# A change to a kernel

A Trainium2 kernel in raw Bass. Each change is traced through the code before it is run; then its result is given, and at the end why.

## The inputs

From the reference program:

~~~python
kernel_name = 'mk_prb_d1_jaxref_r4_11364c'
_drawn_inputs = setup_inputs
def setup_inputs(seed: int=0):
    np.random.seed(seed)
    _w = jnp.asarray
    def _L0_attn_setup():
        import jax, jax.numpy as jnp
        import numpy as np
        DIM = 256
        HEADS = 16
        HEAD_DIM = DIM // HEADS
        B, S = (4, 1024)
        key = jax.random.key(seed)
        ks = jax.random.split(key, 8)
        sc = 1.0 / np.sqrt(DIM)
        return {'x': jax.random.normal(ks[0], (B, S, DIM), dtype=jnp.float32), 'Wq': jax.random.normal(ks[1], (DIM, DIM), dtype=jnp.float32) * sc, 'Wk': jax.random.normal(ks[2], (DIM, DIM), dtype=jnp.float32) * sc, 'Wv': jax.random.normal(ks[3], (DIM, DIM), dtype=jnp.float32) * sc, 'Wp': jax.random.normal(ks[4], (DIM, DIM), dtype=jnp.float32) * sc, 'bp': jnp.zeros((DIM,), dtype=jnp.float32), 'conv_w': jax.random.normal(ks[5], (DIM, 3), dtype=jnp.float32) * (1.0 / np.sqrt(3.0)), 'conv_b': jnp.zeros((DIM,), dtype=jnp.float32)}
    _L0_attn_in = _L0_attn_setup()
    def _L0_ffn_setup():
        import jax, jax.numpy as jnp
        import numpy as np
        DIM = 256
        HIDDEN = 768
        SCALE = 1.0 / 127.0
        def _dequant(w_int, dtype):
            return w_int.astype(dtype) * jnp.asarray(SCALE, dtype)
        key = jax.random.key(seed)
        k_x, k_g, k_u, k_d = jax.random.split(key, 4)
        x = jax.random.normal(k_x, (4, 512, DIM), dtype=jnp.float32)
        w_gate = jax.random.randint(k_g, (HIDDEN, DIM), -127, 128, dtype=jnp.int32)
        w_up = jax.random.randint(k_u, (HIDDEN, DIM), -127, 128, dtype=jnp.int32)
        w_down = jax.random.randint(k_d, (DIM, HIDDEN), -127, 128, dtype=jnp.int32)
        return {'x': x, 'w_gate': w_gate, 'w_up': w_up, 'w_down': w_down}
    _L0_ffn_in = _L0_ffn_setup()
    _d = {'L0_attn_x': _L0_attn_in['x'], 'L0_attn_Wq': _L0_attn_in['Wq'], 'L0_attn_Wk': _L0_attn_in['Wk'], 'L0_attn_Wv': _L0_attn_in['Wv'], 'L0_attn_Wp': _L0_attn_in['Wp'], 'L0_attn_bp': _L0_attn_in['bp'], 'L0_attn_conv_w': _L0_attn_in['conv_w'], 'L0_attn_conv_b': _L0_attn_in['conv_b'], 'L0_ffn_w_gate': _L0_ffn_in['w_gate'], 'L0_ffn_w_up': _L0_ffn_in['w_up'], 'L0_ffn_w_down': _L0_ffn_in['w_down']}
    _x0 = _d['L0_attn_x']
    _d['L0_attn_x'] = jax.random.normal(jax.random.fold_in(jax.random.key(seed), 1), (8, 1024, 256), dtype=_x0.dtype)
    del _x0
    return _d
def setup_inputs(seed=0):
    import zlib
    import numpy as np
    out = dict(_drawn_inputs(seed))
    spreads = {'L0_attn_bp': (0.0, 2.0), 'L0_attn_conv_b': (0.0, 2.0)}
    factors = {'L0_attn_Wq': 64.0,
     'L0_attn_Wk': 64.0,
     'L0_attn_Wv': 64.0,
     'L0_attn_Wp': 8.0,
     'L0_attn_conv_w': 8.0}
    for name, (base, spread) in spreads.items():
        noise = np.random.default_rng([zlib.crc32(name.encode()), seed]).standard_normal(out[name].shape)
        drawn = base * np.exp(spread * noise) if base else spread * noise
        out[name] = jnp.asarray(drawn.astype(out[name].dtype))
    for name, factor in factors.items():
        out[name] = (out[name] * factor).astype(out[name].dtype)
    return out
~~~

## The kernel

This version passes the check below. Parts that the changes do not touch are left out, as marked.

~~~python
from contextlib import ExitStack
import concourse.bass as bass
from concourse import mybir
ALU = mybir.AluOpType
ACT = mybir.ActivationFunctionType
AX = mybir.AxisListType
F32 = mybir.dt.float32
F16 = mybir.dt.float16
I32 = mybir.dt.int32
P = 128
CHUNK = 512
TILES = CHUNK // P
PAIR = 2 * P
BANK = 512
HEADS = 16
# ... lines 16 to 21 stand in the diff
TINY = 2.0 ** -96
def build(nc, x, wqT, wkT, wvT, wpT, bp, conv_w, conv_b, wgT, wuT, wdT, out):
    NB, S, D = x.shape
    HID = wgT.shape[1]
    KT = D // P
    J = HID // P
    HPB = HEADS // KT
    HD = D // HEADS
    CB = S // CHUNK
    AW = P + HPB
    VW = P + 1
    assert CB == 2 and KT == 2 and TILES == 4 and KT * D == BANK and KT * PAIR == BANK
    x_v = x.rearrange("b (c i p) d -> (b c) p i d", c=CB, p=P)
    out_v = out.rearrange("b (c i p) d -> (b c) p i d", c=CB, p=P)
    def at(b, c, per_step, k):
        return b * (CB * per_step) + (c * per_step + k)
    with ExitStack() as ctx:
        def sb(name, shape, dt=F32):
            return ctx.enter_context(nc.sbuf_tensor(name, shape, dt))
        def sem(name):
            return ctx.enter_context(nc.semaphore(name))
        names = ["q", "k", "v", "p"]
        w_raw = {n: sb(f"w{n}_raw", [P, KT, D]) for n in names}
        ffn_raw = {n: sb(f"w{n}_int", [P, HID * D // P], I32) for n in "gud"}
        kv_w = [sb(f"kv_w{h}", [P, KT, 2 * D], F16) for h in "hl"]
        q_w = [sb(f"q_w{h}", [P, KT, D], F16) for h in "hl"]
        p_w = [sb(f"p_w{h}", [P, KT, D], F16) for h in "hl"]
        g_w = [sb(f"g_w{h}", [P, KT, HID], F16) for h in "hl"]
        u_w = [sb(f"u_w{h}", [P, KT, HID], F16) for h in "hl"]
        d_w = [sb(f"d_w{h}", [P, J, D], F16) for h in "hl"]
        cw_raw = sb("cw_raw", [P, KT, 3])
        cb_raw = sb("cb_raw", [P, KT])
        cw = sb("cw", [P, KT, 3])
        cb = sb("cb", [P, KT])
        bp_sb = sb("bp_sb", [P, D])
# ... lines 57 to 64 stand in the diff
        f_max = sb("f_max", [P, NF]); f_all = sb("f_all", [P, NF])
# ... lines 66 to 72 stand in the diff
        q_flip, k_flip = y_sc[:, 9:10], y_sc[:, 10:11]
        x_in = sb("x_in", [P, CB, TILES, D])
        bn_raw = sb("bn_raw", [P, CB, TILES, 6])
        ln_tmp = sb("ln_tmp", [P, 5, TILES])
        neg_mean = sb("neg_mean", [P, CB, TILES])
        var_eps = sb("var_eps", [P, CB, TILES])
        rstd = sb("rstd", [P, CB, TILES])
        xn = sb("xn", [P, TILES, D])
        xb = sb("xb", [P, CB, TILES, D])
# ... lines 82 to 84 left out
        k_neg = sb("k_neg", [P, 2, 2, D])
        k_exp = sb("k_exp", [P, 2, 2, D])
        k_relu = sb("k_relu", [P, 2, 2, D])
        k_sb = sb("k_sb", [P, TILES, D])
# ... lines 89 to 104 left out
        hl = sb("hl", [P, J, CHUNK], F16)
        res = sb("res", [P, CB, TILES, D])
        out_sb = sb("out_sb", [P, CB, TILES, D])
        ps = ctx.enter_context(nc.psum_tensor("ps", [P, 8, BANK], F32))
# ... lines 109 to 111 left out
        STATE = 6
        QKV = [RING[i % 3] for i in range(4)]
        YT = [RING[4 % 3], RING[5 % 3]]
        WP = [RING[6 % 3], RING[7 % 3]]
        XT = [RING[8 % 3], RING[9 % 3]]
        DOWN = [RING[10 % 3], RING[11 % 3]]
        def halves(bank):
            return ps[:, bank, :].rearrange("p (k n) -> p k n", k=2)
        w_in = {n: sem(f"w{n}_loaded") for n in ["q", "k", "v", "p", "g", "u", "d"]}
# ... lines 121 to 131 stand in the diff
        bn_seen, bn_merged, ln_ready = sem("bn_seen"), sem("bn_merged"), sem("ln_ready")
        bn_squared, bn_var = sem("bn_squared"), sem("bn_var")
        rstd_ready, xn_ready, xb_ready = sem("rstd_ready"), sem("xn_ready"), sem("xb_ready")
        xT_done, xT_ready, xl_ready = sem("xT_done"), sem("xT_ready"), sem("xl_ready")
        kv_done, k_parts, v_ready, k_ready = sem("kv_done"), sem("k_parts"), sem("v_ready"), sem("k_ready")
        acc_done, state_ready = sem("acc_done"), sem("state_ready")
        q_done, q_parts, q_ready = sem("q_done"), sem("q_parts"), sem("q_ready")
        k_flipped, q_flipped, q_read = sem("k_flipped"), sem("q_flipped"), sem("q_read")
        qkv_done, den_kept, den_inv, attn_ready = sem("qkv_done"), sem("den_kept"), sem("den_inv"), sem("attn_ready")
        yT_done, y_ready, yh_ready, yl_ready = sem("yT_done"), sem("y_ready"), sem("yh_ready"), sem("yl_ready")
        wp_done, out_ready = sem("wp_done"), sem("out_ready")
        gu_done, silu_ready, hid_ready = sem("gu_done"), sem("silu_ready"), sem("hid_ready")
        hh_ready, hl_ready, down_done, res_ready = sem("hh_ready"), sem("hl_ready"), sem("down_done"), sem("res_ready")
        mid_tap, left_tap, conv_done = sem("mid_tap"), sem("left_tap"), sem("conv_done")
# ... lines 146 to 153 left out
            step(NB - 1, 1, True, True, False)
            step(NB, 0, True, False, False)
            step(NB, 1, True, False, False)
# ... lines 157 to 164 stand in the diff
            for n, w in (("q", wqT), ("p", wpT)):
                sp.dma_start(w_raw[n][:, :, :], w.rearrange("(k p) n -> p k n", p=P)).then_inc(w_in[n], 16)
            sp.dma_start(bp_sb[:, :], bp.rearrange("(o n) -> o n", o=1).broadcast_to([P, D])).then_inc(small_in, 16)
            for n, w in (("g", wgT), ("u", wuT), ("d", wdT)):
                sp.dma_start(ffn_raw[n][:, :].rearrange("p (k n) -> p k n", n=w.shape[1]),
                             w.rearrange("(k p) n -> p k n", p=P)).then_inc(w_in[n], 16)
                if n == "g":
                    sp.dma_start(x_in[:, 1, :, :], x_v[1]).then_inc(x_loaded[1], 16)
            def step(b, c, attend, feed, ahead):
                if attend:
# ... lines 175 to 180 stand in the diff
            for c in range(CB):
# ... lines 182 to 201 stand in the diff
            nc.gpsimd.memset(v_sb[:, :, :, P:VW], 1.0).then_inc(ones_made, 1)
            nc.gpsimd.memset(xT[:, 0, :, 0:1], 0.0).then_inc(ones_made, 1)
            nc.gpsimd.memset(xT[:, 1, :, CHUNK + 1:CHUNK + 2], 0.0).then_inc(ones_made, 1)
# ... lines 205 to 207 left out
            hm = head_mask[:, :].rearrange("p (h e) -> p h e", h=HPB)
            nc.gpsimd.affine_select(out=hm, in_=hm, compare_op=ALU.is_ge, fill=0.0, base=0,
                                    pattern=[[-HD, HPB], [0, HD]], channel_multiplier=1).then_inc(consts, 1)
# ... lines 211 to 227 stand in the diff
            def transposed(b, c, first):
                for p in range(2):
                    act.wait_ge(xT_done, at(b, c, 2, p + 1))
                    src = halves(XT[p])
                    if p == 0 and not (isinstance(b, int) and b == 0):
                        act.wait_ge(conv_done, at(b, c, KT, -KT))
                    nc.scalar.activation(xT[:, c, :, 1 + p * PAIR:1 + (p + 1) * PAIR], src, ACT.Copy)
                    if c == 1 and p == 0:
                        nc.scalar.activation(xT[:, 0, :, CHUNK + 1:CHUNK + 2], src[:, :, 0:1], ACT.Copy)
# ... lines 237 to 251 stand in the diff
                    pb, pc = (b, 0) if c == 1 else (b - 1, 1)
                    if k == 0:
                        if feed:
                            act.wait_ge(xT_ready, at(b, c, 2, 1))
                        if not (isinstance(pb, int) and pb == 0):
                            act.wait_ge(y_ready, at(pb - 1, pc, 2, 2))
                        elif pc == 0:
                            act.wait_ge(taps_made, 2)
                    nc.scalar.activation(local[:, k, pc * CHUNK:(pc + 1) * CHUNK], xT[:, pc, k, 1:1 + CHUNK],
                                         ACT.Identity, scale=cw[:, k, 1:2], bias=cb[:, k:k + 1]).then_inc(mid_tap, 1)
                convolve = past and not (isinstance(b, int) and b == NB and c == 1)
# ... lines 263 to 265 left out
                if feed:
                    for p in range(2):
# ... lines 268 to 271 left out
                        nc.scalar.activation(k_neg[:, p, :, :], ps[:, bank:bank + 2, 0:D], ACT.Relu,
                                             scale=k_flip).then_inc(k_flipped, 1)
                        nc.scalar.activation(k_relu[:, p, :, :], ps[:, bank:bank + 2, 0:D], ACT.Relu,
                                             scale=k_down)
# ... lines 276 to 279 left out
                        for i in range(2):
                            ins = nc.scalar.activation(v_sb[:, 2 * p + i, :, 0:P],
# ... lines 282 to 285 left out
                        nc.scalar.activation(k_exp[:, p, :, :], k_neg[:, p, :, :], ACT.Exp,
                                             scale=-1.0).then_inc(k_parts, 1)
# ... lines 288 to 294 left out
                def y_high(p):
                    cols = slice(p * PAIR, (p + 1) * PAIR)
                    act.wait_ge(y_ready, at(b - 1, c, 2, p + 1))
                    nc.scalar.activation(yh[:, :, cols], y[:, :, cols], ACT.Copy).then_inc(yh_ready, 1)
                def silu(j):
                    act.wait_ge(gu_done, at(b, c, J, j + 1))
                    if past or j >= 2:
                        act.wait_ge(hid_ready, at(b, c, J, j - 1))
                    nc.scalar.activation(act_g[:, j % 2, :], ps[:, gate_bank(j), :], ACT.Silu,
                                         scale=silu_in).then_inc(silu_ready, 1)
                def hidden_high(j):
                    act.wait_ge(hid_ready, at(b, c, J, j + 1))
                    if past and j == 0:
                        act.wait_ge(down_done, at(b, c - 1, 2, 2))
                    nc.scalar.activation(hh[:, j, :], hid[:, j % 2, :], ACT.Copy).then_inc(hh_ready, 1)
                if attend:
                    y_high(0)
                    y_high(1)
# ... lines 313 to 321 stand in the diff
                        if j >= 1:
                            hidden_high(j - 1)
                    hidden_high(J - 1)
# ... lines 325 to 329 left out
        def _(dve):
            def stats(b, c):
                dve.wait_ge(x_loaded[c], (b + 1) * 16)
                for i in range(TILES):
                    nc.vector.bn_stats(bn_raw[:, c, i, :], x_in[:, c, i, :]).then_inc(bn_seen, 1)
                even, odd = bn_raw[:, c, :, 0:3], bn_raw[:, c, :, 3:6]
                total, apart, spread, square, var = (ln_tmp[:, n, :] for n in range(5))
                dve.wait_ge(bn_seen, at(b, c, TILES, TILES))
# ... lines 338 to 342 left out
                nc.vector.scalar_tensor_tensor(out=square, in0=apart, scalar=0.25, in1=apart, op0=ALU.mult,
                                               op1=ALU.mult).then_inc(bn_squared, 1)
                dve.wait_ge(bn_squared, at(b, c, 1, 1))
                nc.vector.scalar_tensor_tensor(out=var, in0=spread, scalar=1.0 / D, in1=square, op0=ALU.mult,
                                               op1=ALU.add).then_inc(bn_var, 1)
                dve.wait_ge(bn_var, at(b, c, 1, 1))
                nc.vector.tensor_scalar(var_eps[:, c, :], var, EPS, X_UP ** -2,
                                        ALU.add, ALU.mult).then_inc(ln_ready, 1)
            def x_low(b, c):
                for p in range(2):
                    cols = slice(p * PAIR, (p + 1) * PAIR)
                    dve.wait_ge(xT_ready, at(b, c, 2, p + 1))
                    nc.vector.tensor_tensor(xl[:, c, :, cols], xT[:, c, :, 1 + p * PAIR:1 + (p + 1) * PAIR], xh[:, c, :, cols],
                                            ALU.subtract).then_inc(xl_ready, 1)
            ops = [0]
            def scale_op(ins):
                ops[0] += 1
# ... lines 360 to 430 stand in the diff
                def normalise(p):
                    tiles = (2 * p, 2 * p + 1)
                    src = {i: ps[:, QKV[i], 0:KT * AW].rearrange("p (k n) -> p k n", k=KT) for i in tiles}
                    for i in tiles:
                        dve.wait_ge(qkv_done, at(b - 1, c, TILES, i + 1))
                        nc.vector.tensor_scalar(den[:, i, :, :], src[i][:, :, P:AW], 1e-6, None,
                                                ALU.max).then_inc(den_kept, 1)
                    for i in tiles:
                        dve.wait_ge(den_kept, at(b - 1, c, TILES, i + 1))
                        nc.vector.reciprocal(rden[:, i, :, :], den[:, i, :, :]).then_inc(den_inv, 1)
                    for i in tiles:
                        dve.wait_ge(den_inv, at(b - 1, c, TILES, i + 1))
                        nc.vector.tensor_tensor(attn[:, i, :].rearrange("p (k h e) -> p k h e", k=KT, h=HPB),
                                                src[i][:, :, 0:P].rearrange("p k (h e) -> p k h e", h=HPB),
                                                rden[:, i, :, :].unsqueeze(3).broadcast_to([P, KT, HPB, HD]),
                                                ALU.mult).then_inc(attn_ready, 1)
# ... lines 447 to 480 left out
                def tap(k, side):
                    pb, pc = (b, 0) if c == 1 else (b - 1, 1)
                    done, before = (left_tap, mid_tap) if side == 0 else (conv_done, left_tap)
# ... lines 484 to 488 left out
                def put_state():
                    dve.wait_ge(acc_done, at(b, c, 2, 2))
                    acc = halves(STATE)
                    for k in range(KT):
                        nc.vector.tensor_tensor(state[:, k, 0:P], acc[:, k, 0:P], head_mask[:, :], ALU.mult)
                        ins = nc.vector.tensor_scalar(state[:, k, P:AW], head_mask[:, 0:P:HD],
                                                      acc[:, k, P:P + 1], None, ALU.mult)
                    ins.then_inc(state_ready, 1)
                def output(p):
                    dve.wait_ge(wp_done, at(b - 1, c, 2, p + 1))
                    if not (isinstance(b, int) and b == 1):
                        dve.wait_ge(out_stored[c], (b - 1) * 16)
                    nc.vector.scalar_tensor_tensor(out=out_sb[:, c, 2 * p:2 * p + 2, :], in0=halves(WP[p]),
                                                   scalar=y_down, in1=res[:, c, 2 * p:2 * p + 2, :],
                                                   op0=ALU.mult, op1=ALU.add).then_inc(out_ready, 1)
                convolve = past and not (isinstance(b, int) and b == NB and c == 1)
                if convolve:
                    tap(0, 0)
# ... lines 507 to 514 stand in the diff
                    normalise(1)
                if convolve:
# ... lines 517 to 524 stand in the diff
                if ahead:
                    stats(nb, ncx)
                if feed:
                    dve.wait_ge(q_parts, at(b, c, 1, 1))
                    nc.vector.tensor_tensor(q_sb[:, c, :, :], q_exp[:, :, :], q_relu[:, :, :],
                                            ALU.add).then_inc(q_ready, 1)
                if attend:
                    y_low(0)
# ... lines 533 to 538 stand in the diff
                        if j >= 1:
                            hidden_low(j - 1)
# ... lines 541 to 548 left out
                if feed:
                    hidden_low(J - 1)
                if ahead:
                    x_low(nb, ncx)
# ... lines 553 to 571 left out
        def _(pe):
            def transpose_x(b, c, attend, first):
                for p in range(2):
# ... lines 575 to 586 left out
                    for i in range(2):
                        for k in range(KT):
                            ins = nc.tensor.transpose(ps[:, XT[p], k * PAIR + i * P:k * PAIR + (i + 1) * P],
                                                      xn[:, 2 * p + i, k * P:(k + 1) * P], ident[:, :])
                    ins.then_inc(xT_done, 1)
            def three(dst, stat, mov):
                terms = [(0, 0), (1, 0), (0, 1)]
                for n, (s, m) in enumerate(terms):
                    for k in range(KT):
                        ins = nc.tensor.matmul(dst, stat(s, k), mov(m, k), start=(n == 0 and k == 0),
                                               stop=(n == len(terms) - 1 and k == KT - 1))
# ... lines 598 to 605 stand in the diff
                x2 = [xh, xl]
                y2 = [yh, yl]
                def project_kv(p):
                    pe.wait_ge(xl_ready, at(b, c, 2, p + 1))
                    if past:
                        pe.wait_ge(hid_ready, at(b, c - 1, J, J - p))
                    for i in range(2):
                        t = slice((2 * p + i) * P, (2 * p + i + 1) * P)
                        ins = three(ps[:, 2 * p + i, :], lambda s, k: x2[s][:, c, k, t], lambda m, k: kv_w[m][:, k, :])
                    ins.then_inc(kv_done, 1)
                def accumulate(p):
                    pe.wait_ge(k_ready, at(b, c, 2, p + 1))
                    pe.wait_ge(v_ready, at(b, c, 2, p + 1))
                    if c == 0 and p == 0 and not zero:
                        pe.wait_ge(state_ready, b)
                    for i in (2 * p, 2 * p + 1):
                        for k in range(KT):
                            ins = nc.tensor.matmul(ps[:, STATE, k * D:k * D + VW], k_sb[:, i, k * P:(k + 1) * P],
                                                   v_sb[:, i, k, :], start=(c == 0 and i == 0 and k == 0),
                                                   stop=(c == CB - 1 and i == TILES - 1), skip_group_check=True)
                    ins.then_inc(acc_done, 1)
# ... lines 627 to 633 stand in the diff
                    ins.then_inc(q_done, 1)
                def query(i):
# ... lines 636 to 652 left out
                    if i == 3:
                        pe.wait_ge(attn_ready, at(b - 1, c, TILES, 1))
                    for k in range(KT):
                        ins = nc.tensor.matmul(ps[:, QKV[i], k * AW:(k + 1) * AW], q_sb[:, c, k, i * P:(i + 1) * P],
                                               state[:, k, :], start=True, stop=True)
                    ins.then_inc(qkv_done, 1)
                def transpose_attn(p):
                    pe.wait_ge(attn_ready, at(b - 1, c, TILES, 2 * p + 2))
                    for i in range(2):
                        for k in range(KT):
                            ins = nc.tensor.transpose(ps[:, YT[p], k * PAIR + i * P:k * PAIR + (i + 1) * P],
# ... lines 664 to 669 stand in the diff
                        ins = three(ps[:, WP[p], i * D:(i + 1) * D], lambda s, k: y2[s][:, k, t],
                                    lambda m, k: p_w[m][:, k, :])
                    ins.then_inc(wp_done, 1)
                def gate_up(j):
# ... lines 674 to 677 left out
                    else:
                        pe.wait_ge(hid_ready, at(b, c, J, j - 1))
                    for n, w in enumerate((g_w, u_w)):
                        dst = ps[:, gate_bank(j) + n, :]
                        cols = slice(j * P, (j + 1) * P)
# ... lines 683 to 688 stand in the diff
                                                 xh[:, c, k, :], start=False, stop=False)
                    for n, w in enumerate((g_w, u_w)):
                        for k in range(KT):
                            ins = nc.tensor.matmul(ps[:, gate_bank(j) + n, :], w[0][:, k, j * P:(j + 1) * P],
                                                   xl[:, c, k, :], start=False, stop=(k == KT - 1))
                    ins.then_inc(gu_done, 1)
                def down(p):
                    if p == 0:
                        if attend:
                            pe.wait_ge(out_ready, at(b - 1, c, 2, 2))
                        elif past:
# ... lines 700 to 705 left out
                    def both(h, w, j, start=False, stop=False):
                        for i in range(2):
                            t = slice((2 * p + i) * P, (2 * p + i + 1) * P)
# ... lines 709 to 714 stand in the diff
                        both(hh, d_w[0], j, start=(j == 0))
                    with pe.If(wide_weights):
                        for j in range(J):
                            both(hh, d_w[1], j)
                    for j in range(J):
                        if p == 0:
                            pe.wait_ge(hl_ready, at(b, c, J, j + 1))
                        ins = both(hl, d_w[0], j, stop=(j == J - 1))
                    ins.then_inc(down_done, 1)
# ... lines 724 to 738 left out
                if feed:
                    accumulate(0)
# ... lines 741 to 749 stand in the diff
                if attend:
                    project_y(0)
                if feed:
                    for j in range(2, J):
# ... lines 754 to 762 left out
            flag = [None]
# ... lines 764 to 784 left out
~~~

## The check

Each version is built for the chip and then run in the instruction-level simulator with its race detector on. The run must end, and the outputs must be finite and agree with the reference within bounds. A version can fail by a data race, a semaphore race, a deadlock, NaN or inf, wrong values, a read of memory that it has not written, or a refusal by the build. The simulator fills memory that was never written with NaN and refuses most reads of bytes that still belong to an earlier tile.

## Change 1, to the kernel above

~~~diff
--- before.py
+++ after.py
@@ -16,6 +16,7 @@
 EPS = 1e-5
 FFN_SCALE = 1.0 / 127.0
 EXPONENT = 0x7F800000
+EXACT_INT = 2048.0
 X_UP = 2.0 ** 10
 W_UP = 2.0 ** 14
 H_DOWN = 2.0 ** -20
@@ -57,8 +58,9 @@
         ident = sb("ident", [P, P])
         head_mask = sb("head_mask", [P, P])
         half = sb("half", [P, TILES])
-        A_COLS = {"q": 0, "k": 1, "v": 2, "p": 3, "cw": 4, "cb": 5}
+        A_COLS = {"k": 0, "v": 1, "q": 2, "p": 3, "cw": 4, "cb": 5}
         F_COLS = {"g": 0, "u": 1, "d": 2}
+        EARLY = 2
         NA, NF = len(A_COLS), len(F_COLS)
         a_max = sb("a_max", [P, NA]); a_all = sb("a_all", [P, NA])
         a_pow = sb("a_pow", [P, NA]); a_up = sb("a_up", [P, NA])
@@ -66,7 +68,9 @@
         f_pow = sb("f_pow", [P, NF]); f_up = sb("f_up", [P, NF])
         y_sc = sb("y_sc", [P, 11])
         f_sc = sb("f_sc", [P, 6])
-        lo_max = sb("lo_max", [P, NF]); lo_one = sb("lo_one", [P, 1]); lo_all = sb("lo_all", [P, 1])
+        wide = sb("wide", [P, NF]); wide_any = sb("wide_any", [P, 1])
+        def a_col(of, name):
+            return of[:, A_COLS[name]:A_COLS[name] + 1]
         q_down, k_down = y_sc[:, 0:1], y_sc[:, 1:2]
         y_up, tap_up, attn_to_y, y_down = y_sc[:, 2:3], y_sc[:, 3:4], y_sc[:, 4:5], y_sc[:, 5:6]
         silu_in, h_mul, f_down = f_sc[:, 0:1], f_sc[:, 1:2], f_sc[:, 2:3]
@@ -121,11 +125,13 @@
         small_in = sem("small_loaded")
         consts = sem("consts_made")
         ones_made = sem("ones_made")
+        kv_maxed, kv_reduced, kv_scaled = sem("kv_maxed"), sem("kv_reduced"), sem("kv_scaled")
         a_maxed, a_reduced, a_scaled = sem("a_maxed"), sem("a_reduced"), sem("a_scaled")
         f_maxed, f_reduced, f_scaled = sem("f_maxed"), sem("f_reduced"), sem("f_scaled")
         small_op = sem("scale_steps")
-        w_hi, w_lo = sem("w_hi"), sem("w_lo")
-        lo_maxed, lo_reduced, lo_steps = sem("lo_maxed"), sem("lo_reduced"), sem("lo_steps")
+        kv_hi, kv_lo, qp_hi, qp_lo = sem("kv_hi"), sem("kv_lo"), sem("qp_hi"), sem("qp_lo")
+        ffn_hi, ffn_lo = sem("ffn_hi"), sem("ffn_lo")
+        wide_seen = sem("wide_seen")
         taps_made = sem("taps_made")
         x_loaded = [sem(f"x_loaded{c}") for c in range(CB)]
         out_stored = [sem(f"out_stored{c}") for c in range(CB)]
@@ -157,8 +163,6 @@
         @block.sync
         def _(sp):
             sp.dma_start(x_in[:, 0, :, :], x_v[0]).then_inc(x_loaded[0], 16)
-            for n, w in (("k", wkT), ("v", wvT)):
-                sp.dma_start(w_raw[n][:, :, :], w.rearrange("(k p) n -> p k n", p=P)).then_inc(w_in[n], 16)
             sp.dma_start(cw_raw[:, :, :], conv_w.rearrange("(k p) t -> p k t", p=P)).then_inc(small_in, 16)
             sp.dma_start(cb_raw[:, :], conv_b.rearrange("(k p) -> p k", p=P),
                          allow_slow_non_contiguous=True).then_inc(small_in, 16)
@@ -175,6 +179,8 @@
                     sp.wait_ge(out_ready, at(b - 1, c, 2, 2))
                     sp.dma_start(out_v[CB * b + (c - CB)], out_sb[:, c, :, :]).then_inc(out_stored[c], 16)
                 if feed and not (isinstance(b, int) and b == NB - 1):
+                    if isinstance(b, int) and b == 0 and c == 0:
+                        sp.wait_ge(xb_ready, 1)
                     sp.wait_ge(xn_ready, at(b, c, 2, 2))
                     sp.dma_start(x_in[:, c, :, :], x_v[CB * b + (c + CB)]).then_inc(x_loaded[c], 16)
             run(sp, step)
@@ -182,20 +188,25 @@
                 sp.wait_ge(out_stored[c], 16 * NB)
         @block.gpsimd
         def _(pool):
-            def layernorm(b, c, first):
+            def add_bias(b, c):
+                nc.gpsimd.tensor_tensor(xb[:, c, :, :], x_in[:, c, :, :],
+                                        bp_sb[:, :].unsqueeze(1).broadcast_to([P, TILES, D]),
+                                        ALU.add).then_inc(xb_ready, 1)
+            def normalise(c, i):
+                return nc.gpsimd.tensor_scalar(xn[:, i, :], x_in[:, c, i, :], neg_mean[:, c, i:i + 1],
+                                               rstd[:, c, i:i + 1], ALU.add, ALU.mult)
+            def layernorm(b, c):
                 pool.wait_ge(ln_ready, at(b, c, 1, 1))
                 nc.gpsimd.tensor_tensor(rstd[:, c, :], var_eps[:, c, :], half[:, :], ALU.pow).then_inc(rstd_ready, 1)
                 pool.wait_ge(rstd_ready, at(b, c, 1, 1))
-                if not first:
-                    pool.wait_ge(xT_done, at(b, c - 1, 2, 2))
-                nc.gpsimd.tensor_tensor(xb[:, c, :, :], x_in[:, c, :, :],
-                                        bp_sb[:, :].unsqueeze(1).broadcast_to([P, TILES, D]),
-                                        ALU.add).then_inc(xb_ready, 1)
+                pool.wait_ge(xT_done, at(b, c - 1, 2, 2))
+                add_bias(b, c)
                 for i in range(TILES):
-                    ins = nc.gpsimd.tensor_scalar(xn[:, i, :], x_in[:, c, i, :], neg_mean[:, c, i:i + 1],
-                                                  rstd[:, c, i:i + 1], ALU.add, ALU.mult)
+                    ins = normalise(c, i)
                     if i % 2 == 1:
                         ins.then_inc(xn_ready, 1)
+            def across(dst, src):
+                return nc.gpsimd.partition_all_reduce(dst, src, P, bass.bass_isa.ReduceOp.max)
             nc.gpsimd.memset(half[:, :], -0.5).then_inc(consts, 1)
             nc.gpsimd.memset(ident[:, :], 0.0).then_inc(consts, 1)
             nc.gpsimd.memset(head_mask[:, :], 1.0).then_inc(consts, 1)
@@ -211,17 +222,24 @@
             pool.wait_ge(consts, 5)
             nc.gpsimd.affine_select(out=hm, in_=hm, compare_op=ALU.is_ge, fill=0.0, base=HD - 1,
                                     pattern=[[HD, HPB], [0, HD]], channel_multiplier=-1).then_inc(consts, 1)
-            pool.wait_ge(a_maxed, NA)
-            nc.gpsimd.partition_all_reduce(a_all[:, :], a_max[:, :], P, bass.bass_isa.ReduceOp.max).then_inc(a_reduced, 1)
+            pool.wait_ge(ln_ready, 1)
+            nc.gpsimd.tensor_tensor(rstd[:, 0, :], var_eps[:, 0, :], half[:, :], ALU.pow).then_inc(rstd_ready, 1)
+            pool.wait_ge(rstd_ready, 1)
+            normalise(0, 0)
+            normalise(0, 1).then_inc(xn_ready, 1)
+            pool.wait_ge(kv_maxed, EARLY)
+            across(a_all[:, 0:EARLY], a_max[:, 0:EARLY]).then_inc(kv_reduced, 1)
+            normalise(0, 2)
+            normalise(0, 3).then_inc(xn_ready, 1)
+            pool.wait_ge(a_maxed, NA - EARLY)
+            across(a_all[:, EARLY:NA], a_max[:, EARLY:NA]).then_inc(a_reduced, 1)
             pool.wait_ge(small_in, 48)
-            layernorm(0, 0, True)
+            add_bias(0, 0)
             pool.wait_ge(f_maxed, NF)
-            nc.gpsimd.partition_all_reduce(f_all[:, :], f_max[:, :], P, bass.bass_isa.ReduceOp.max).then_inc(f_reduced, 1)
-            pool.wait_ge(lo_steps, 1)
-            nc.gpsimd.partition_all_reduce(lo_all[:, :], lo_one[:, :], P, bass.bass_isa.ReduceOp.max).then_inc(lo_reduced, 1)
+            across(f_all[:, :], f_max[:, :]).then_inc(f_reduced, 1)
             def step(b, c, attend, feed, ahead):
                 if ahead:
-                    layernorm(*((b, 1) if c == 0 else (b + 1, 0)), False)
+                    layernorm(*((b, 1) if c == 0 else (b + 1, 0)))
             run(pool, step)
         @block.scalar
         def _(act):
@@ -237,15 +255,18 @@
                         act.wait_ge(xT_ready, at(b, 0, 2, 2))
                         nc.scalar.activation(xT[:, 1, :, 0:1], xT[:, 0, :, CHUNK:CHUNK + 1], ACT.Copy)
                     nc.scalar.activation(xh[:, c, :, p * PAIR:(p + 1) * PAIR], src, ACT.Copy).then_inc(xT_ready, 1)
-            def high(dst, src, scale):
-                nc.scalar.activation(dst, src, ACT.Copy, scale=scale).then_inc(w_hi, 1)
+            for n, w in (("k", wkT), ("v", wvT)):
+                act.dma_start(w_raw[n][:, :, :], w.rearrange("(k p) n -> p k n", p=P)).then_inc(w_in[n], 16)
             nc.scalar.preload_act_table(ACT.Exp)
+            def high(dst, src, scale, done):
+                nc.scalar.activation(dst, src, ACT.Copy, scale=scale).then_inc(done, 1)
+            act.wait_ge(kv_scaled, 1)
+            high(kv_w[0][:, :, 0:D], w_raw["k"][:, :, :], a_col(a_up, "k"), kv_hi)
+            high(kv_w[0][:, :, D:2 * D], w_raw["v"][:, :, :], a_col(a_up, "v"), kv_hi)
+            transposed(0, 0, True)
             act.wait_ge(a_scaled, 1)
-            high(kv_w[0][:, :, 0:D], w_raw["k"][:, :, :], a_up[:, 1:2])
-            high(kv_w[0][:, :, D:2 * D], w_raw["v"][:, :, :], a_up[:, 2:3])
-            transposed(0, 0, True)
-            high(q_w[0][:, :, :], w_raw["q"][:, :, :], a_up[:, 0:1])
-            high(p_w[0][:, :, :], w_raw["p"][:, :, :], a_up[:, 3:4])
+            high(q_w[0][:, :, :], w_raw["q"][:, :, :], a_col(a_up, "q"), qp_hi)
+            high(p_w[0][:, :, :], w_raw["p"][:, :, :], a_col(a_up, "p"), qp_hi)
             def step(b, c, attend, feed, ahead):
                 past = not (isinstance(b, int) and b == 0 and c == 0)
                 def middle_tap(k):
@@ -313,9 +334,7 @@
                 if feed:
                     if isinstance(b, int) and b == 0 and c == 0:
                         act.wait_ge(f_scaled, 1)
-                        high(g_w[0][:, :, :], ffn_raw["g"][:, :].rearrange("p (k n) -> p k n", k=KT), f_up[:, 0:1])
-                        high(u_w[0][:, :, :], ffn_raw["u"][:, :].rearrange("p (k n) -> p k n", k=KT), f_up[:, 1:2])
-                        high(d_w[0][:, :, :], ffn_raw["d"][:, :].rearrange("p (k n) -> p k n", k=J), f_up[:, 2:3])
+                        high(d_w[0][:, :, :], ffn_raw["d"][:, :].rearrange("p (k n) -> p k n", k=J), f_up[:, 2:3], ffn_hi)
                     nc.scalar.preload_act_table(ACT.Silu)
                     for j in range(J):
                         silu(j)
@@ -360,71 +379,87 @@
                 ins.then_inc(small_op, 1)
                 dve.wait_ge(small_op, ops[0])
             def powers(pow_, up, largest):
-                scale_op(nc.vector.tensor_scalar(pow_[:, :], largest[:, :], TINY, None, ALU.max))
-                scale_op(nc.vector.tensor_scalar(pow_[:, :].bitcast(I32), pow_[:, :].bitcast(I32), EXPONENT, None,
+                scale_op(nc.vector.tensor_scalar(pow_, largest, TINY, None, ALU.max))
+                scale_op(nc.vector.tensor_scalar(pow_.bitcast(I32), pow_.bitcast(I32), EXPONENT, None,
                                                  ALU.bitwise_and))
-                scale_op(nc.vector.reciprocal(up[:, :], pow_[:, :]))
-                scale_op(nc.vector.tensor_scalar(up[:, :], up[:, :], W_UP, None, ALU.mult))
+                scale_op(nc.vector.reciprocal(up, pow_))
+                scale_op(nc.vector.tensor_scalar(up, up, W_UP, None, ALU.mult))
             def largest(dst, src, dims):
                 return nc.vector.tensor_reduce(dst, src, dims, ALU.max, apply_absolute_value=True)
-            def low(dst, src, scale, hi, n):
-                dve.wait_ge(w_hi, n)
+            def low(dst, src, scale, hi, halved, n, done):
+                dve.wait_ge(halved, n)
                 nc.vector.scalar_tensor_tensor(out=dst, in0=src, scalar=scale, in1=hi, op0=ALU.mult,
-                                               op1=ALU.subtract).then_inc(w_lo, 1)
+                                               op1=ALU.subtract).then_inc(done, 1)
+            def attention_maxima(names, done):
+                for n in names:
+                    dve.wait_ge(w_in[n], 16)
+                    largest(a_col(a_max, n), w_raw[n][:, :, :], AX.XY).then_inc(done, 1)
+            def ffn_maximum(n):
+                dve.wait_ge(w_in[n], 16)
+                largest(f_max[:, F_COLS[n]:F_COLS[n] + 1], ffn_raw[n][:, :], AX.X).then_inc(f_maxed, 1)
             stats(0, 0)
-            for n in ["k", "v", "q", "p"]:
-                dve.wait_ge(w_in[n], 16)
-                largest(a_max[:, A_COLS[n]:A_COLS[n] + 1], w_raw[n][:, :, :], AX.XY).then_inc(a_maxed, 1)
+            attention_maxima(["k", "v"], kv_maxed)
+            attention_maxima(["q", "p"], a_maxed)
             dve.wait_ge(small_in, 48)
-            largest(a_max[:, 4:5], cw_raw[:, :, :], AX.XY).then_inc(a_maxed, 1)
-            largest(a_max[:, 5:6], cb_raw[:, :], AX.X).then_inc(a_maxed, 1)
+            largest(a_col(a_max, "cw"), cw_raw[:, :, :], AX.XY).then_inc(a_maxed, 1)
+            largest(a_col(a_max, "cb"), cb_raw[:, :], AX.X).then_inc(a_maxed, 1)
+            dve.wait_ge(kv_reduced, 1)
+            powers(a_pow[:, 0:EARLY], a_up[:, 0:EARLY], a_all[:, 0:EARLY])
+            nc.vector.tensor_scalar(k_flip, a_col(a_pow, "k"), -1.0 / (X_UP * W_UP), None, ALU.mult)
+            nc.vector.tensor_scalar(k_down, a_col(a_pow, "k"), 1.0 / (X_UP * W_UP), None,
+                                    ALU.mult).then_inc(kv_scaled, 1)
+            low(kv_w[1][:, :, 0:D], w_raw["k"][:, :, :], a_col(a_up, "k"), kv_w[0][:, :, 0:D], kv_hi, 1, kv_lo)
+            low(kv_w[1][:, :, D:2 * D], w_raw["v"][:, :, :], a_col(a_up, "v"), kv_w[0][:, :, D:2 * D], kv_hi, 2, kv_lo)
+            x_low(0, 0)
             dve.wait_ge(a_reduced, 1)
-            powers(a_pow, a_up, a_all)
-            nc.vector.tensor_scalar(q_down, a_pow[:, 0:1], 1.0 / (X_UP * W_UP), None, ALU.mult)
-            nc.vector.tensor_scalar(q_flip, a_pow[:, 0:1], -1.0 / (X_UP * W_UP), None, ALU.mult)
-            nc.vector.tensor_scalar(k_flip, a_pow[:, 1:2], -1.0 / (X_UP * W_UP), None, ALU.mult)
-            nc.vector.tensor_scalar(k_down, a_pow[:, 1:2], 1.0 / (X_UP * W_UP), None, ALU.mult).then_inc(a_scaled, 1)
-            low(kv_w[1][:, :, 0:D], w_raw["k"][:, :, :], a_up[:, 1:2], kv_w[0][:, :, 0:D], 1)
-            low(kv_w[1][:, :, D:2 * D], w_raw["v"][:, :, :], a_up[:, 2:3], kv_w[0][:, :, D:2 * D], 2)
-            x_low(0, 0)
-            t = [y_sc[:, 6:7], y_sc[:, 7:8], y_sc[:, 8:9]]
-            scale_op(nc.vector.tensor_scalar(t[0], a_pow[:, 2:3], 512.0, None, ALU.mult))
-            scale_op(nc.vector.scalar_tensor_tensor(out=t[1], in0=a_pow[:, 4:5], scalar=128.0, in1=t[0],
-                                                    op0=ALU.mult, op1=ALU.add))
-            scale_op(nc.vector.scalar_tensor_tensor(out=t[0], in0=a_pow[:, 5:6], scalar=2.0, in1=t[1],
-                                                    op0=ALU.mult, op1=ALU.add))
-            scale_op(nc.vector.tensor_scalar(t[1].bitcast(I32), t[0].bitcast(I32), EXPONENT, None, ALU.bitwise_and))
-            scale_op(nc.vector.reciprocal(t[2], t[1]))
-            scale_op(nc.vector.tensor_scalar(y_up, t[2], W_UP, None, ALU.mult))
-            scale_op(nc.vector.tensor_scalar(tap_up, y_up, 1.0 / X_UP, None, ALU.mult))
-            scale_op(nc.vector.scalar_tensor_tensor(out=attn_to_y, in0=a_pow[:, 2:3], scalar=1.0 / (X_UP * W_UP),
-                                                    in1=y_up, op0=ALU.mult, op1=ALU.mult))
-            scale_op(nc.vector.scalar_tensor_tensor(out=y_down, in0=a_pow[:, 3:4], scalar=W_UP ** -2, in1=t[1],
-                                                    op0=ALU.mult, op1=ALU.mult))
-            nc.vector.tensor_scalar(cw[:, :, :], cw_raw[:, :, :], tap_up, None, ALU.mult).then_inc(taps_made, 1)
-            nc.vector.tensor_scalar(cb[:, :], cb_raw[:, :], y_up, None, ALU.mult).then_inc(taps_made, 1)
-            low(q_w[1][:, :, :], w_raw["q"][:, :, :], a_up[:, 0:1], q_w[0][:, :, :], 3)
-            low(p_w[1][:, :, :], w_raw["p"][:, :, :], a_up[:, 3:4], p_w[0][:, :, :], 4)
+            powers(a_pow[:, EARLY:NA], a_up[:, EARLY:NA], a_all[:, EARLY:NA])
+            nc.vector.tensor_scalar(q_flip, a_col(a_pow, "q"), -1.0 / (X_UP * W_UP), None, ALU.mult)
+            nc.vector.tensor_scalar(q_down, a_col(a_pow, "q"), 1.0 / (X_UP * W_UP), None, ALU.mult).then_inc(a_scaled, 1)
+            ffn_maximum("g")
+            low(q_w[1][:, :, :], w_raw["q"][:, :, :], a_col(a_up, "q"), q_w[0][:, :, :], qp_hi, 1, qp_lo)
+            low(p_w[1][:, :, :], w_raw["p"][:, :, :], a_col(a_up, "p"), p_w[0][:, :, :], qp_hi, 2, qp_lo)
+            ffn_maximum("u")
+            ffn_maximum("d")
             def ffn_scales():
-                for i, n in enumerate("gud"):
-                    dve.wait_ge(w_in[n], 16)
-                    largest(f_max[:, i:i + 1], ffn_raw[n][:, :], AX.X).then_inc(f_maxed, 1)
                 dve.wait_ge(f_reduced, 1)
-                powers(f_pow, f_up, f_all)
-                scale_op(nc.vector.tensor_scalar(silu_in, f_pow[:, 0:1], FFN_SCALE / (X_UP * W_UP), None, ALU.mult))
-                scale_op(nc.vector.tensor_scalar(h_mul, f_up[:, 0:1], H_DOWN / W_UP, None, ALU.mult))
+                powers(f_pow[:, :], f_up[:, :], f_all[:, :])
+                nc.vector.tensor_scalar(silu_in, f_pow[:, 0:1], FFN_SCALE / (X_UP * W_UP), None, ALU.mult)
+                nc.vector.tensor_scalar(h_mul, f_up[:, 0:1], H_DOWN / W_UP, None, ALU.mult)
+                nc.vector.tensor_scalar(wide[:, :], f_all[:, :], EXACT_INT, None, ALU.is_gt)
                 scale_op(nc.vector.scalar_tensor_tensor(out=f_sc[:, 3:4], in0=f_pow[:, 0:1],
                                                         scalar=FFN_SCALE ** 2 / (H_DOWN * X_UP * W_UP * W_UP),
                                                         in1=f_pow[:, 1:2], op0=ALU.mult, op1=ALU.mult))
+                nc.vector.tensor_reduce(wide_any[:, :], wide[:, :], AX.X, ALU.max).then_inc(wide_seen, 1)
                 nc.vector.tensor_tensor(f_down, f_sc[:, 3:4], f_pow[:, 2:3], ALU.mult).then_inc(f_scaled, 1)
+            def ffn_high(n, w):
+                i = F_COLS[n]
+                nc.vector.tensor_scalar(w[0][:, :, :], ffn_raw[n][:, :].rearrange("p (k n) -> p k n", k=KT),
+                                        f_up[:, i:i + 1], None, ALU.mult).then_inc(ffn_hi, 1)
             def ffn_low_halves():
-                for i, (n, w, k) in enumerate((("g", g_w, KT), ("u", u_w, KT), ("d", d_w, J))):
-                    low(w[1][:, :, :], ffn_raw[n][:, :].rearrange("p (k n) -> p k n", k=k), f_up[:, i:i + 1],
-                        w[0][:, :, :], 5 + i)
-                    dve.wait_ge(w_lo, 5 + i)
-                    largest(lo_max[:, i:i + 1], w[1][:, :, :], AX.XY).then_inc(lo_maxed, 1)
-                dve.wait_ge(lo_maxed, NF)
-                largest(lo_one[:, :], lo_max[:, :], AX.X).then_inc(lo_steps, 1)
+                dve.wait_ge(wide_seen, 1)
+                any_wide = dve.value_load(wide_any[0:1, 0:1].bitcast(I32))
+                with dve.If(any_wide):
+                    for i, (n, w, k) in enumerate((("g", g_w, KT), ("u", u_w, KT), ("d", d_w, J))):
+                        low(w[1][:, :, :], ffn_raw[n][:, :].rearrange("p (k n) -> p k n", k=k), f_up[:, i:i + 1],
+                            w[0][:, :, :], ffn_hi, NF, ffn_lo)
+            def attention_scales():
+                t = [y_sc[:, 6:7], y_sc[:, 7:8], y_sc[:, 8:9]]
+                scale_op(nc.vector.tensor_scalar(t[0], a_col(a_pow, "v"), 512.0, None, ALU.mult))
+                scale_op(nc.vector.scalar_tensor_tensor(out=t[1], in0=a_col(a_pow, "cw"), scalar=128.0, in1=t[0],
+                                                        op0=ALU.mult, op1=ALU.add))
+                scale_op(nc.vector.scalar_tensor_tensor(out=t[0], in0=a_col(a_pow, "cb"), scalar=2.0, in1=t[1],
+                                                        op0=ALU.mult, op1=ALU.add))
+                scale_op(nc.vector.tensor_scalar(t[1].bitcast(I32), t[0].bitcast(I32), EXPONENT, None,
+                                                 ALU.bitwise_and))
+                scale_op(nc.vector.reciprocal(t[2], t[1]))
+                scale_op(nc.vector.tensor_scalar(y_up, t[2], W_UP, None, ALU.mult))
+                nc.vector.tensor_scalar(cb[:, :], cb_raw[:, :], y_up, None, ALU.mult).then_inc(taps_made, 1)
+                nc.vector.scalar_tensor_tensor(out=attn_to_y, in0=a_col(a_pow, "v"), scalar=1.0 / (X_UP * W_UP),
+                                               in1=y_up, op0=ALU.mult, op1=ALU.mult)
+                nc.vector.scalar_tensor_tensor(out=y_down, in0=a_col(a_pow, "p"), scalar=W_UP ** -2, in1=t[1],
+                                               op0=ALU.mult, op1=ALU.mult)
+                scale_op(nc.vector.tensor_scalar(tap_up, y_up, 1.0 / X_UP, None, ALU.mult))
+                nc.vector.tensor_scalar(cw[:, :, :], cw_raw[:, :, :], tap_up, None, ALU.mult).then_inc(taps_made, 1)
             def step(b, c, attend, feed, ahead):
                 past = not (isinstance(b, int) and b == 0 and c == 0)
                 nb, ncx = (b, 1) if c == 0 else (b + 1, 0)
@@ -507,8 +542,13 @@
                     tap(1, 0)
                 if attend:
                     normalise(0)
+                if not past:
+                    ffn_scales()
+                    ffn_high("g", g_w)
                 if feed:
                     put_k(0)
+                if not past:
+                    ffn_high("u", u_w)
                 if convolve:
                     tap(0, 2)
                 if attend:
@@ -517,8 +557,6 @@
                     tap(1, 2)
                 if feed:
                     put_k(1)
-                    if not past:
-                        ffn_scales()
                 if attend:
                     put_y(0)
                     put_y(1)
@@ -533,6 +571,7 @@
                     y_low(1)
                 if not past:
                     ffn_low_halves()
+                    attention_scales()
                 if feed:
                     for j in range(J):
                         hidden(j)
@@ -598,8 +637,8 @@
                 return ins
             pe.wait_ge(consts, 6)
             transpose_x(0, 0, False, True)
-            pe.wait_ge(w_hi, 2)
-            pe.wait_ge(w_lo, 2)
+            pe.wait_ge(kv_hi, 2)
+            pe.wait_ge(kv_lo, 2)
             def step(b, c, attend, feed, ahead, wide=None):
                 zero = isinstance(b, int) and b == 0
                 past = not (zero and c == 0)
@@ -627,7 +666,8 @@
                 def project_q():
                     pe.wait_ge(v_ready, at(b, c, 2, 1))
                     if zero and c == 0:
-                        pe.wait_ge(w_lo, 3)
+                        pe.wait_ge(qp_hi, 1)
+                        pe.wait_ge(qp_lo, 1)
                     for m in range(KT):
                         ins = three(ps[:, m, :], lambda s, k: q_w[s][:, k, m * P:(m + 1) * P],
                                     lambda s, k: x2[s][:, c, k, :])
@@ -664,6 +704,9 @@
                                                       attn[:, 2 * p + i, k * P:(k + 1) * P], ident[:, :])
                     ins.then_inc(yT_done, 1)
                 def project_y(p):
+                    if isinstance(b, int) and b == 1 and c == 0 and p == 0:
+                        pe.wait_ge(qp_hi, 2)
+                        pe.wait_ge(qp_lo, 2)
                     pe.wait_ge(yl_ready, at(b - 1, c, 2, p + 1))
                     for i in range(2):
                         t = slice((2 * p + i) * P, (2 * p + i + 1) * P)
@@ -683,6 +726,7 @@
                         for k in range(KT):
                             nc.tensor.matmul(dst, w[0][:, k, cols], xh[:, c, k, :], start=(k == 0), stop=False)
                     with pe.If(wide_weights):
+                        pe.wait_ge(ffn_lo, NF)
                         for n, w in enumerate((g_w, u_w)):
                             for k in range(KT):
                                 nc.tensor.matmul(ps[:, gate_bank(j) + n, :], w[1][:, k, j * P:(j + 1) * P],
@@ -709,6 +753,8 @@
                             ins = nc.tensor.matmul(ps[:, DOWN[p], i * D:(i + 1) * D], h[:, j, t], w[:, j, :],
                                                    start=start and i == 0, stop=stop, skip_group_check=True)
                         return ins
+                    if zero and c == 0 and p == 0:
+                        pe.wait_ge(ffn_hi, 3)
                     for j in range(J):
                         if p == 0:
                             pe.wait_ge(hh_ready, at(b, c, J, j + 1))
@@ -741,9 +787,9 @@
                     accumulate(1)
                 if feed:
                     if zero and c == 0:
-                        pe.wait_ge(w_hi, 7)
-                        pe.wait_ge(lo_reduced, 1)
-                        flag[0] = pe.value_load(lo_all[0:1, 0:1].bitcast(I32))
+                        pe.wait_ge(ffn_hi, 2)
+                        pe.wait_ge(wide_seen, 1)
+                        flag[0] = pe.value_load(wide_any[0:1, 0:1].bitcast(I32))
                     wide_weights = flag[0]
                     gate_up(0)
                     gate_up(1)
~~~

### Trace

1. The hunks, in the diff's order.
   - `EXACT_INT` is added. `A_COLS` is reordered to k0 v1 q2 p3 cw4 cb5, with `EARLY = 2`.
   - `lo_max`, `lo_one`, `lo_all` are replaced by `wide` [P,3] and `wide_any` [P,1].
   - Semaphores `w_hi`/`w_lo`/`lo_*` split into `kv_*`, `qp_*`, `ffn_hi`, `ffn_lo`, `wide_seen`.
   - SP loses the k and v loads and gains a wait on `xb_ready` at (0,0).
   - Pool splits the first layernorm around two reductions.
   - ACT issues the k and v loads and converts kv, then q/p; of the FFN weights only `d_w[0]`.
   - DVE gets split scales, conversion of `g_w[0]` and `u_w[0]`, a conditional low half, and later `attention_scales`.
   - PE gets new waits.

2. Columns and counts. `attention_maxima(["k","v"], kv_maxed)` gives 2, which meets `EARLY`. q, p, cw and cb give `a_maxed` 4 = `NA - EARLY` = 6 - 2. Columns 0:2 and 2:6 of `a_max` are each written before their reduction. `powers` runs once over 0:2 and once over 2:6. All single-column uses go through `a_col`, so the reordering is consistent.

3. Pool start-up. `ln_ready` 1 precedes the `pow`; `rstd_ready` 1 precedes `normalise(0, 0)`. `xn_ready` reaches 1 after tile 1 and 2 after tile 3. Can the reload of `x_in[:, 0]` overtake the bias add, now issued after the normalisation? SP adds `sp.wait_ge(xb_ready, 1)` ahead of `xn_ready` 2, so that closes. For later steps `layernorm` waits `at(0, 0, 2, 2)` = 2 for (0,1) and `at(b+1, -1, 2, 2)` = 4(b+1) for the next batch: the earlier values.

4. Is there a cycle at start-up? DVE does statistics, k/v maxima, q/p maxima, cw and cb, then waits `kv_reduced`. Pool needs `kv_maxed`, then `a_maxed`, both already issued. ACT waits `kv_scaled`, converts k and v, then `transposed(0, 0, True)` needs `xT_done`, which needs `xn_ready`. DVE `low` waits `kv_hi` 1 and 2, then `x_low` waits `xT_ready`. ACT next waits `a_scaled`, which DVE gives after `a_reduced`. Every edge points backwards; no cycle.

5. DVE read-after-write on its own results. The Trainium skill's VectorE page says the drain does not make a same-engine read safe without a semaphore. `wide` is read by `tensor_reduce(wide_any, ...)`; between them stands `scale_op(... f_sc[:, 3:4] ...)`, whose wait follows `wide` in a FIFO queue. `silu_in` and `h_mul` stand before the same wait. `attn_to_y` and `y_down` stand before the `tap_up` `scale_op`. `y_up` is waited for before its readers. These close.

6. `attention_scales` runs late in step (0,0). Who reads `cw` and `cb` first? ACT's `middle_tap` with pb = 0, pc = 0 waits `taps_made` 2; cb gives 1, cw gives 2. DVE's `tap` names `mid_tap` as what comes before its first side. `attn_to_y` has readers in later steps only, as far as printed lines show.

7. The flag. `wide` holds 1.0 or 0.0; bitcast, 0x3F800000 or 0. Weights reach 127, so it is 0. 127 × 2^14/64 = 32512 is exact in fp16, so skipping the low half loses nothing. `g_w[1]`, `u_w[1]` and `d_w[1]` are unwritten, and every read is in `pe.If(wide_weights)`. The `ffn_lo` wait sits in that branch too. Both loads of the flag follow `wide_seen` 1. The values agree.

8. New operands. `tensor_scalar` reads int32 in SBUF with an fp32 [P,1] scalar and writes fp16; the VectorE page says integers are converted to fp32. The k and v loads from ACT's queue are plain copies, with 16 per semaphore. Legal.

9. `project_q` needs `qp_hi` 1 and `qp_lo` 1. q is first on each. `project_y` needs 2; even where that branch is not taken, DVE's `yl_ready` comes after the p low half, itself after `qp_hi` 2.

10. `ffn_hi`. Three increments: DVE `ffn_high("g", g_w)`, DVE `ffn_high("u", u_w)`, and ACT `high(d_w[0] ..., ffn_hi)`. Waits: PE `ffn_hi, 2` before `gate_up(0)`, PE `ffn_hi, 3` in `down`, DVE `ffn_hi, NF` in the untaken branch. Can 2 be reached by g and d, with u still unwritten? ACT's d conversion waits only `f_scaled`, given at the end of `ffn_scales`. DVE then does g, `put_k(0)`, u. Printed lines place ACT's d after its own k and attention work, with no wait on u. So g = 1, d = 2, u = 3 is a possible order of increments.

11. Does another edge protect the data? PE's `accumulate(1)` stands before the wait and takes `k_ready` 2, from `put_k(1)`, issued on DVE after u. DVE is strict FIFO, so `u_w[0]` is complete when PE arrives. The bytes are ordered by that route. Values are therefore right, and a data race is not the issue.

12. The semaphore itself is another matter. The threshold 2 names no particular pair: ACT's increment is ordered neither with DVE's u increment nor with PE's wait. The former `w_hi` had all seven increments from ACT alone, so a partial count identified its writers. Waits for 3 take the total and are unambiguous; the wait for 2 is not. A check that asks whether different increments can meet a wait finds exactly this one. Whether it credits the `k_ready` edge cannot be read from the code.

13. Weighing. Start-up order, counts, flag and operands close. The remaining exposure is `pe.wait_ge(ffn_hi, 2)` with producers on two engines, which would be reported as a semaphore race despite sound data. If the `k_ready` edge is credited, the version should pass. The forecast leans to the semaphore race, without certainty.

Verdict before the run: it fails with a semaphore race (chance of passing: 42 in 100).

### Result

The version passed the check.

## Why change 1 passed

A near version failed with a data race:

~~~text
RaceCondition: Single-core race (core 0)
WRITE(x_in) without proper synchronization with prior op READ(x_in) which is Pool instruction #26, but this WRITE is only synchronized with Pool instructions through #22. The current op is SDMA packets on HWDGE queue of SP (qSPDynamicHW) engines 0,1,2,3,4,5,6,7,8,9,10,11,12,13,14,15 (#10 on engine 0).
Prior Instruction I-158 :  PL TensorTensor wait:S[small_loaded]>=48 out=[dt.float32@xb_set:[[2048, 128], [1, 1024]]] in=[dt.float32@x_in_set:[[2048, 128], [1, 1024]], dt.float32@bp_sb_set:[[256, 128], [0, 4], [1, 256]]] op=AluOpType.add  update:S[xb_ready]++1
[cut]
~~~

From that version to this one:

~~~diff
--- before.py
+++ after.py
@@ -180,4 +180,6 @@
                     sp.dma_start(out_v[CB * b + (c - CB)], out_sb[:, c, :, :]).then_inc(out_stored[c], 16)
                 if feed and not (isinstance(b, int) and b == NB - 1):
+                    if isinstance(b, int) and b == 0 and c == 0:
+                        sp.wait_ge(xb_ready, 1)
                     sp.wait_ge(xn_ready, at(b, c, 2, 2))
                     sp.dma_start(x_in[:, c, :, :], x_v[CB * b + (c + CB)]).then_inc(x_loaded[c], 16)
@@ -414,8 +416,9 @@
             nc.vector.tensor_scalar(q_flip, a_col(a_pow, "q"), -1.0 / (X_UP * W_UP), None, ALU.mult)
             nc.vector.tensor_scalar(q_down, a_col(a_pow, "q"), 1.0 / (X_UP * W_UP), None, ALU.mult).then_inc(a_scaled, 1)
-            for n in "gud":
-                ffn_maximum(n)
+            ffn_maximum("g")
             low(q_w[1][:, :, :], w_raw["q"][:, :, :], a_col(a_up, "q"), q_w[0][:, :, :], qp_hi, 1, qp_lo)
             low(p_w[1][:, :, :], w_raw["p"][:, :, :], a_col(a_up, "p"), p_w[0][:, :, :], qp_hi, 2, qp_lo)
+            ffn_maximum("u")
+            ffn_maximum("d")
             def ffn_scales():
                 dve.wait_ge(f_reduced, 1)
~~~

The place most easily broken is the refill of `x_in[:, 0]`. The change moves the bias add for (0,0) after both normalising halves, as `add_bias(0, 0)` behind `pool.wait_ge(small_in, 48)`. In the kernel before, the add stood ahead of the `tensor_scalar` operations that raise `xn_ready`, so the old wait on `xn_ready` 2 stood behind it. Now that count comes before the add, and SP could reload the buffer while Pool still reads it.

The line that keeps it right is `sp.wait_ge(xb_ready, 1)`, taken at b = 0, c = 0.

The near version lacks it. Its message names a WRITE of `x_in` from SP's queue against a READ by Pool instruction #26, synchronised only through #22. The prior instruction printed is the add that reads `x_in` and `bp_sb` and updates `xb_ready`. The rule, from the message, is that a DMA write must be ordered after an earlier read of the same bytes.

The wait on `ffn_hi` 2 also held. `accumulate(1)` stands before it on PE and takes `k_ready` 2; `put_k(1)` follows `ffn_high("u", u_w)` on DVE. That edge puts both DVE increments before the wait. The pass itself prints no reason.

On a chip. No chip run of this version is shown, and a pass in the simulator leaves that open.

The trace in hindsight. Step 12 went wrong. It set aside the ordering found in step 11 and treated `pe.wait_ge(ffn_hi, 2)` as a semaphore race because its increments come from two engines. The assumption left unchecked was that ACT's increment could stand in for DVE's u increment. By step 11's own reading, u is done before PE reaches that wait. DVE issues g before u, so both DVE increments are in and the count is at least 2, whether or not ACT's has come. The extra increment cannot release PE early. So nothing was left to ask about ACT's increment: the wait is met without it. Step 13 then let the supposed semaphore race outweigh sound closings.

Step 3 asked the right question about `x_in` and closed it with the right line.

Step 7's arithmetic holds only where the power is 64; smaller maxima give smaller powers and are exact as well.

To carry over. When an operation that reads a buffer is moved behind the increment that frees the buffer, check that the refill waits on that operation too. When a partial count has producers on two engines, check whether another wait already puts the needed increments before it, and, if none does, whether any increment that it does not count is ordered after it or after the ones that it counts.
